# Linear-attention transformer block with top-2 mixture-of-experts feed-forward

A Trainium2 kernel in raw Bass, and a series of changes to it. Each change is traced through the code, then its result is given.

The sequence is cut into 16 steps of 128 tokens for four batches, and call `body(j, c)` on each engine issues the front of step c (projections, features, values, with the norm of step c+1), the back of step c-1 (scores, attention, state, most of the output), the last output block and the routing of step c-2 (`ro`) and the slot and scatter work of step c-3 (`sc`). The arguments `front` and `back` can switch one half of a call off, while `ro` and `sc` depend on neither. Most matrix operands are split into high and low 16-bit parts, the high part by ScalarE and the low part by VectorE or GpSimd. Buffers such as `xs`, `w1raw`, `kn` and the PSUM bank `pU` are reused from step to step, and only counted semaphores order the five queues. After the steps, the scattered rows are loaded by expert in tiles of 256 rows and sent through the expert layers.

## The inputs

The reference program's inputs, by name, type and shape:

~~~text
L0_attn_x: float32 [4, 2048, 256]
L0_attn_mask: int32 [4, 512]
L0_attn_Wq: float32 [256, 256]
L0_attn_bq: float32 [256]
L0_attn_Wk: float32 [256, 256]
L0_attn_bk: float32 [256]
L0_attn_Wv: float32 [256, 256]
L0_attn_bv: float32 [256]
L0_attn_Wo: float32 [256, 256]
L0_attn_bo: float32 [256]
L0_ffn_router_w: float32 [8, 256]
L0_ffn_w1: float32 [8, 512, 256]
L0_ffn_b1: float32 [8, 512]
L0_ffn_w2: float32 [8, 256, 512]
L0_ffn_b2: float32 [8, 256]
~~~

## The kernel

This version passes the check below. Parts that the changes do not touch are left out, as marked.

~~~python
import math
from contextlib import ExitStack
import concourse.bass as bass
from concourse import mybir
F32, F16, BF16 = mybir.dt.float32, mybir.dt.float16, mybir.dt.bfloat16
I32, U32 = mybir.dt.int32, mybir.dt.uint32
ACT = mybir.ActivationFunctionType
ALU = mybir.AluOpType
AX = mybir.AxisListType
P = 128
B, S, D = 4, 2048, 256
H, HD = 16, 16
E, F = 8, 512
T = B * S
C = 128
STEPS = S // C
KC = D // P
VC = HD + 1
HC = H // KC
PAIRS = H // 2
STACK = 3 * 2 * HD
FC = F // P
MT = 256
CAP = T + MT
NT = (2 * T + E * (MT - 1)) // MT
DUMMY = E * CAP
ROWS = DUMMY + E * MT
ROW = D + 4
TOKEN, PROB1, PROB2, FIRST = range(D, ROW)
WS = 16.0
QS = 0.5
EPS = 1e-5
DEN_EPS = 1e-6 * QS * QS
C_IDENT, C_IOTA8, C_CAPS, C_TRI8, C_TILES = 0, 128, 136, 144, 208
C_POW, C_LN, C_PAD, C_TOKEN, C_END = 280, 284, 285, 287, 287 + STEPS * B
H_TRI, H_ONES, H_END = 0, 128, 256
B_IDENT, B_MASK, B_BLOCK, B_END = 0, P, P + C, P + C + KC * HC * VC
def constants():
# ... lines 39 to 56 left out
    b[:, B_BLOCK:] = np.tile(np.repeat(p[:, None] // HD == np.arange(HC), VC, axis=1), (1, KC))
    return f, h, b
def build(nc, x, wqkvo, bqk, bv, bo, rw, w1, b1, w2, b2, cf, ch, cb, out):
    qk_dram = nc.dram_tensor("qk_parts", (2, 2, 4, P, B * C), F16, kind="Internal").ap()
    xg_dram = nc.dram_tensor("expert_in", (ROWS, ROW), F32, kind="Internal").ap()
    x_steps = x.rearrange("(b i p) d -> i p b d", b=B, p=C)
    out_steps = out[0:T].rearrange("(b i p) d -> i p b d", b=B, p=C)
    with ExitStack() as ctx:
        def sem(name):
            return ctx.enter_context(nc.semaphore(name))
        def sb(name, shape, dt, where=ctx):
            return where.enter_context(nc.sbuf_tensor(name, shape, dt))
        def ps(name):
            return ctx.enter_context(nc.psum_tensor(name, [P, 512], F32))
# ... lines 71 to 166 left out
        LOGITS, POS = KC * C, KC * C + B * E
        consts_in = sem("consts_in")
        cf_in = sem("cf_in")
        CONSTS = 16 * 7
# ... lines 171 to 202 left out
        TAB = 14
        RT = 11
        def front_of(j, c):
            return 2 * j + c, j + c // 2
        LOOP0, LOOP1 = 5, 15
        END = STEPS + 3
        def iterations(engine, body):
# ... lines 210 to 217 left out
            for c in range(LOOP1, END):
                body(0, c)
        def real(j, c):
            return not isinstance(j, int) or 0 <= c < STEPS
        xg_in = [sem("xg_in0"), sem("xg_in1")]
# ... lines 223 to 233 left out
        def tiles(engine, body, first=-2):
            for c in range(first, 2):
                body(0, c)
            with engine.Fori(0, (NT - 5) // 2) as j:
                for c in (2, 3):
                    body(j, c)
            for c in range(2 + (NT - 5) // 2 * 2, NT):
                body(0, c)
        def is_tile(j, c):
            return not isinstance(j, int) or 0 <= c < NT
        def feature_rows(m, par):
            return qf[:, par, m] if m < 2 else kf[:, m - 2]
        def carry_wait(engine):
            engine.sem_inc(passed[engine.engine], 1)
        block = ctx.enter_context(nc.Block())
        @block.sync
        def _(sp):
            sp.dma_start(xs[:], x_steps[0]).then_inc(x_in, 16)
            sp.dma_start(cfs[:], cf).then_inc(cf_in, 16)
            sp.dma_start(bqks[:], bqk).then_inc(consts_in, 16)
            sp.dma_start(chs[:], ch).then_inc(consts_in, 16)
            sp.dma_start(bvs[:], bv.partition_broadcast(P)).then_inc(consts_in, 16)
            sp.dma_start(bos[:], bo.partition_broadcast(P)).then_inc(consts_in, 16)
            sp.dma_start(rws[:], rw.rearrange("(k p) e -> p k e", p=P)).then_inc(consts_in, 16)
            sp.dma_start(b1s[:], b1).then_inc(consts_in, 16)
            sp.dma_start(w1raw[:], w1[:, 0:F]).then_inc(w1_in, 16)
            def body(j, c, front=True, back=True):
                i, _ = front_of(j, c)
                r, _ = front_of(j, c - 2)
                fr, ro, nx = front and real(j, c), real(j, c - 2), front and real(j, c + 1)
                if nx:
                    sp.wait_ge(xn_done, 4 * i + 4)
                    sp.dma_start(xs[:], x_steps[bass.ds(i + 1, 1)].rearrange("i p b d -> p (i b) d")).then_inc(x_in, 16)
                if ro:
                    sp.wait_ge(x1_done, 4 * r + 4)
                    sp.dma_start(out_steps[bass.ds(r, 1)].rearrange("i p b d -> p (i b) d"), x1[:]).then_inc(x1_out, 16)
                if fr:
                    par = c % 2
                    sp.dma_start(xr[:, par], x_steps[bass.ds(i, 1)].rearrange("i p b d -> p (i b) d")).then_inc(xr_in, 16)
                    sp.wait_ge(qk_hi, 4 * i + 4)
                    sp.wait_ge(qk_lo, 4 * i + 4)
                    if c >= 2:
# ... lines 276 to 279 left out
                    if c >= 2:
                        sp.wait_ge(sc_ps, 16 * (i - 1))
                    else:
                        sp.wait_ge(wsplit_lo, 4)
                        sp.wait_ge(qst_zero, 2)
                    rows = qk_dram[par].rearrange("h (t k) p n -> h t (k p) n", t=2)
                    for part in range(3):
                        src = rows[part // 2, 1].rearrange("(a r) n -> r a n", r=2 * HD)
                        sp.dma_start(kst[2 * HD * part:2 * HD * (part + 1), par], src).then_inc(stack_in[par], 16)
                        src = rows[part % 2, 0].rearrange("(a e d) n -> e d a n", e=2, d=HD)
                        for e in range(2):
                            r0 = 2 * HD * part + HD * e
                            sp.dma_start(qst[r0:r0 + HD, par, :, e], src[e]).then_inc(stack_in[par], 16)
                if fr and nx:
                    sp.wait_ge(w1_lo, i + 1)
                    sp.dma_start(w1raw[:], w1[:, bass.ds(i * F + F, F)]).then_inc(w1_in, 16)
                if c == 0:
                    sp.wait_ge(pads_set, 2)
                    for n in range(E):
                        sp.dma_start(xg_dram[DUMMY + n * MT:DUMMY + (n + 1) * MT].rearrange("(s p) d -> p s d", p=P),
                                     pads[:]).then_inc(pads_out, 16)
                    sp.dma_start(out[T:T + MT].rearrange("(s p) d -> p s d", p=P), pads[:, :, 0:D]).then_inc(pads_out, 16)
                if c == STEPS:
                    for n in range(W2Q):
                        sp.wait_ge(*((sc_ps, 16 * STEPS) if n < W2Q // 2 else (o_ps, 4 * STEPS)))
                        sp.dma_start(w2raw[:, n * W2E:(n + 1) * W2E].rearrange("p e f d -> p (e f d)"),
                                     w2[:, n * W2E * FC * D:(n + 1) * W2E * FC * D]).then_inc(w2_in[n], 16)
                    sp.wait_ge(u_ps, 4 * STEPS)
                    sp.dma_start(b2s[:].rearrange("p e d -> p (e d)"), b2.partition_broadcast(P)).then_inc(b2_in, 16)
            iterations(sp, body)
            sp.wait_ge(tail_done, 1)
            for e in range(E):
                row = sp.value_load(tails_i[0:1, e:e + 1], min_val=0, max_val=ROWS - MT)
                sp.dma_start(xg_dram[bass.ds(row, MT)].rearrange("(s p) d -> p s d", p=P), pads[:]).then_inc(tail_out, 16)
            sp.wait_ge(tab, TAB)
            sp.wait_ge(tail_out, 16 * E)
            sp.wait_ge(pads_out, 16 * (E + 1))
            for n in range(2):
                sp.wait_ge(scat_out[n], 128 * STEPS // 2)
            def load(j, c):
                t, th = front_of(j, c)
                if not is_tile(j, c):
                    return
                row = sp.value_load(table[0:1, 0, bass.ds(t, 1)], min_val=0, max_val=ROWS - MT)
                if c >= 2:
                    sp.wait_ge(gt_ps, t - 1)
                    sp.wait_ge(meta, t - 1)
                sp.dma_start(xg[:, c % 2], xg_dram[bass.ds(row, MT), :].rearrange("(s p) d -> p s d", p=P)).then_inc(xg_in[c % 2], 16)
            tiles(sp, load, 0)
        @block.tensor
        def _(pe):
            def split3(out, lhs, rhs, n, first=True):
                terms = [(a, b_, k) for a, b_ in ((0, 0), (0, 1), (1, 0)) for k in range(n)]
                for t, (a, b_, k) in enumerate(terms):
                    mm = nc.tensor.matmul(out, lhs(a, k), rhs(b_, k), start=(t == 0), stop=(t == len(terms) - 1))
                return mm
            def body(j, c, front=True, back=True):
                i, _ = front_of(j, c)
                s, _ = front_of(j, c - 1)
                r, _ = front_of(j, c - 2)
                q, _ = front_of(j, c - 3)
                fr, bk, ro, sc = front and real(j, c), back and real(j, c - 1), real(j, c - 2), real(j, c - 3)
                turn_k = front and real(j, c - 1)
                par, sp_ = c % 2, (c - 1) % 2
                first_s, first_r = c == 1, c == 2
                def x_transposes(k):
                    if k == 0:
                        pe.wait_ge(xn_done, 4 * i + 4)
                    if c >= 1:
                        pe.wait_ge(v_done, 2 * i - 1 + k)
                    for b in range(B):
                        mm = nc.tensor.transpose(pF[k][:, b * C:(b + 1) * C], xn[:, b, k * P:(k + 1) * P], ident)
                    mm.then_inc(xT_ps, 1)
                def project(m):
                    if m == 0:
                        pe.wait_ge(xT_lo, 2 * i + 2)
                        if c == 0:
                            pe.wait_ge(wsplit_lo, 4)
                    if m >= 2:
                        pe.wait_ge(qk_lin, 4 * i + m - 1)
                    w, k0 = m // 2, (m % 2) * P
                    split3(pF[m % 2][:], lambda a, k: was[:, a, w, k, k0:k0 + P], lambda a, k: xT[:, a, k], KC).then_inc(qk_ps, 1)
                def values(n):
                    pe.wait_ge(qk_lin, 4 * i + 3 + n)
                    for b in (2 * n, 2 * n + 1):
                        mm = split3(pF[n][:, (b % 2) * D:(b % 2 + 1) * D], lambda a, k: xT[:, a, k, b * C:(b + 1) * C],
                                    lambda a, k: was[:, a, 2, k], KC)
                    mm.then_inc(v_ps, 1)
                def k_rows(n):
                    if n == 0:
                        pe.wait_ge(qk_f, 4 * s + 4)
                        if not first_s:
                            pe.wait_ge(ut_done, 4 * s)
                    else:
                        pe.wait_ge(kn_done, 2 * s + 1)
                    for b in (2 * n, 2 * n + 1):
                        for k in range(KC):
                            c0 = (b % 2) * D + k * P
                            mm = nc.tensor.transpose(pU[:, c0:c0 + P], kf[:, k, b * C:(b + 1) * C], ident)
                    mm.then_inc(kn_ps, 1)
                def scores(b, n):
                    g = 16 * s + 4 * b + n
                    if b == n == 0:
                        pe.wait_ge(stack_in[sp_], 144 * (j + (c - 1) // 2 + 1))
                    if not (first_s and 4 * b + n < 2):
                        pe.wait_ge(sc_lo, g - 1)
                    o = pS[n % 2]
                    nc.tensor.matmul(o[:], ident16, mask16, start=True, stop=False, skip_group_check=True)
                    for e in range(2):
                        pr = 2 * n + e
                        mm = nc.tensor.matmul(o[:, e * 2 * C:(e + 1) * 2 * C], kst[0:STACK, sp_, pr, b * C:(b + 1) * C],
                                              qst[0:STACK, sp_, pr, :, b * C:(b + 1) * C], start=False, stop=(e == 1),
                                              skip_group_check=True)
                    mm.then_inc(sc_ps, 1)
# ... lines 394 to 419 left out
                def out_transpose(s, b):
                    g = 4 * s + b
                    pe.wait_ge(at_done, g + 1)
                    for k in range(KC):
                        mm = nc.tensor.transpose(pA[:, k * C:(k + 1) * C], at[:, k * P:(k + 1) * P], ident)
                    mm.then_inc(aT_ps, 1)
                def out_project(s, b):
                    g = 4 * s + b
                    pe.wait_ge(aT_lo, g + 1)
                    if not (first_s and b == 0):
                        pe.wait_ge(x1_done, g)
                    split3(pA[:, D:2 * D], lambda a, k: aT[:, a, k], lambda a, k: was[:, a, 3, k], KC).then_inc(wo_ps, 1)
# ... lines 432 to 439 left out
                def route_logits(b):
                    g = 4 * r + b
                    pe.wait_ge(xn2T_done, g + 1)
                    for k in range(KC):
                        mm = nc.tensor.matmul(pR[:, LOGITS + b * E:LOGITS + (b + 1) * E], xn2T[:, b % 2, k], rws[:, k],
                                              start=(k == 0), stop=(k == KC - 1))
                    mm.then_inc(lg_ps, 1)
                def route_positions():
                    pe.wait_ge(cnt_done, q + 1)
                    if c != 3:
                        pe.wait_ge(carry_done, q)
                    else:
                        pe.wait_ge(zero_set, 2)
                    o = pR[:, POS:POS + B * E]
# ... lines 454 to 457 left out
                                         cnt[:, 0:B - d].rearrange("p b e -> p (b e)"), start=False, stop=False,
                                         skip_group_check=True)
                    nc.tensor.matmul(o, chs[:, H_ONES:H_ONES + P], carry[:].unsqueeze(1).to_broadcast([P, B, E]), start=False,
                                     stop=True, skip_group_check=True).then_inc(pos_ps, 1)
                if fr:
                    x_transposes(0)
                    x_transposes(1)
                if bk:
                    scores(0, 0)
                if turn_k:
                    k_rows(0)
                if ro:
                    out_transpose(r, 3)
                if bk:
                    scores(0, 1)
                if sc:
                    route_positions()
                if c == STEPS + 1:
                    out_project(r, 3)
                    for b in range(B):
# ... lines 478 to 482 left out
                    project(0)
                if bk:
                    scores(0, 2)
                if ro:
                    out_project(r, 3)
                if fr:
                    project(1)
                if bk:
                    scores(0, 3)
                if turn_k:
                    k_rows(1)
                if bk:
                    scores(1, 0)
                if fr:
                    project(2)
                if bk:
                    attend(0)
                    scores(1, 1)
                if fr:
                    project(3)
                if bk:
# ... lines 504 to 543 left out
                if bk:
                    attend(3)
            pe.wait_ge(cf_in, 16)
            pe.wait_ge(consts_in, CONSTS)
            iterations(pe, body)
            pe.wait_ge(carry_done, STEPS)
            pe.wait_ge(slot_done, STEPS)
            nc.tensor.matmul(pR[:, 0:E], chs[:, H_ONES:H_ONES + P], carry[:], start=True, stop=True).then_inc(tot_ps, 1)
            def tile(j, c):
# ... lines 553 to 596 left out
        def _(act):
# ... lines 598 to 602 left out
            for w in range(4):
                nc.scalar.activation(was[:, 0, w], raw.rearrange("p (w k n) -> p w k n", w=4, k=KC)[:, w], ACT.Copy,
                                     scale=WS).then_inc(wsplit_hi, 1)
            act.wait_ge(cf_in, 16)
            act.wait_ge(consts_in, CONSTS)
            def body(j, c, front=True, back=True):
                i, _ = front_of(j, c)
                s, _ = front_of(j, c - 1)
                r, _ = front_of(j, c - 2)
                q, _ = front_of(j, c - 3)
                fr, bk, ro, sc = front and real(j, c), back and real(j, c - 1), real(j, c - 2), real(j, c - 3)
                turn_k = front and real(j, c - 1)
                par = c % 2
                def kn_rows(n):
                    act.wait_ge(kn_ps, 2 * s + 1 + n)
                    if c >= 2:
                        act.wait_ge(u_ps, 4 * s)
                    nc.scalar.activation(kn[:, 2 * n:2 * n + 2].rearrange("p b d -> p (b d)"), pU[:], ACT.Copy).then_inc(kn_done, 1)
                def score_hi(b, n):
                    g = 16 * s + 4 * b + n
                    act.wait_ge(sc_ps, g + 1)
                    if n == 0 and not (c == 1 and b < 2):
                        act.wait_ge(o_ps, 4 * s + b - 1)
                    nc.scalar.activation(ahl[:, b % 2, 0, n * 4 * C:(n + 1) * 4 * C], pS[n % 2][:], ACT.Relu).then_inc(sc_hi, 1)
                def x_hi(k):
                    act.wait_ge(xT_ps, 2 * i + k + 1)
                    if c >= 1:
                        act.wait_ge(v_ps, 2 * i)
                    nc.scalar.activation(xT[:, 0, k], pF[k][:], ACT.Copy).then_inc(xT_hi, 1)
                def feature_in(m):
                    act.wait_ge(qk_ps, 4 * i + m + 1)
                    if not (c == 0 and m < 2):
                        act.wait_ge(qk_f, 4 * i + m - 1)
                    e_, l_ = et[:, m % 2], lt[:, m % 2]
                    nc.scalar.activation(e_, pF[m % 2][:], ACT.Relu, bias=negb[:, m:m + 1], scale=-1.0 / WS).then_inc(qk_neg, 1)
                    nc.scalar.activation(l_, pF[m % 2][:], ACT.Relu, bias=linb[:, m:m + 1], scale=QS / WS).then_inc(qk_lin, 1)
                def feature_exp(m):
                    e_ = et[:, m % 2]
                    act.wait_ge(qk_neg, 8 * i + 2 * m + 1)
                    nc.scalar.activation(e_, e_, ACT.Exp, bias=cfs[:, C_LN:C_LN + 1], scale=-1.0).then_inc(qk_neg, 1)
                def feature(m):
                    feature_in(m)
                    feature_exp(m)
                def qk_high(m):
                    act.wait_ge(qk_f, 4 * i + m + 1)
                    if c >= 1:
                        act.wait_ge(qk_out, 16 * i)
                    nc.scalar.activation(qkhl[:, 0, m], feature_rows(m, par), ACT.Copy).then_inc(qk_hi, 1)
                def v_high():
                    act.wait_ge(v_done, 2 * i + 2)
                    if c >= 2:
                        act.wait_ge(o_ps, 4 * (i - 1))
                    nc.scalar.activation(vhl[:, par, 0].rearrange("p b n -> p (b n)"),
                                         v[:, par].rearrange("p b h c -> p (b h c)"), ACT.Copy).then_inc(v_hi, 1)
                def row_copy(b):
                    g = 4 * r + b
                    act.wait_ge(xn2T_ps, g + 1)
                    if not (c == 2 and b < 2):
                        act.wait_ge(lg_ps, g - 1)
                    nc.scalar.activation(xn2T[:, b % 2].rearrange("p k n -> p (k n)"), route_bank(c, b)[:, 0:KC * C],
                                         ACT.Copy).then_inc(xn2T_done, 1)
                def out_hi(s, b):
                    g = 4 * s + b
                    act.wait_ge(aT_ps, g + 1)
                    nc.scalar.activation(aT[:, 0].rearrange("p k n -> p (k n)"), pA[:, 0:KC * C], ACT.Copy).then_inc(aT_hi, 1)
                def w1_high():
                    act.wait_ge(w1_in, 16 * i + 16)
                    nc.scalar.activation(w1s[:, 0, bass.ds(i, 1)].rearrange("p i f -> p (i f)"), w1raw[:], ACT.Copy,
                                         scale=WS).then_inc(w1_hi, 1)
                if fr:
                    x_hi(0)
                    x_hi(1)
                if bk:
                    score_hi(0, 0)
                if turn_k:
                    kn_rows(0)
                if ro:
                    out_hi(r, 3)
                if bk:
                    score_hi(0, 1)
                if sc:
                    act.wait_ge(top_gap, q + 1)
                    nc.scalar.activation(pd[:, 1], pd[:, 0], ACT.Exp).then_inc(top_exp, 1)
                if c == STEPS + 1:
                    w2_high(0)
                    w2_high(1)
                if fr:
                    w1_high()
                    feature(0)
                if bk:
                    score_hi(0, 2)
                if fr:
                    feature(1)
                if bk:
                    score_hi(0, 3)
                if turn_k:
                    kn_rows(1)
                if fr:
                    qk_high(0)
                if bk:
                    score_hi(1, 0)
                if fr:
                    feature(2)
                    qk_high(1)
                if bk:
                    score_hi(1, 1)
                if bk:
                    out_hi(s, 0)
                if fr:
                    feature_in(3)
                if bk:
                    score_hi(1, 2)
                if ro:
                    row_copy(0)
                if fr:
                    feature_exp(3)
                if bk:
                    score_hi(1, 3)
                if fr:
                    qk_high(2)
                if ro:
                    row_copy(1)
                if bk:
                    score_hi(2, 0)
                if fr:
# ... lines 728 to 738 left out
                    score_hi(2, 3)
                if bk:
                    score_hi(3, 0)
                    score_hi(3, 1)
                    out_hi(s, 2)
                    score_hi(3, 2)
                    score_hi(3, 3)
                if fr:
                    v_high()
            def w2_high(n):
                act.wait_ge(w2_in[n], 16)
                nc.scalar.activation(w2s[:, 0, n * W2E:(n + 1) * W2E].rearrange("p e f d -> p (e f d)"),
                                     w2raw[:, n * W2E:(n + 1) * W2E].rearrange("p e f d -> p (e f d)"), ACT.Copy,
                                     scale=WS).then_inc(w2_hi, 1)
            iterations(act, body)
            for n in range(2, W2Q):
                w2_high(n)
            def tile(j, c):
                t, _ = front_of(j, c)
                if is_tile(j, c + 1):
                    p1 = (c + 1) % 2
                    e = act.value_load(table[0:1, 1, bass.ds(t + 1, 1)], min_val=0, max_val=E - 1)
                    if c + 1 >= 2:
                        act.wait_ge(g_lo, t)
                    for f in range(FC):
                        act.wait_ge(h_ps, 2 * t + 3 + f // 2)
                        nc.scalar.activation(g[:, p1, f], hidden[p1][f // 2][:, (f % 2) * MT:(f % 2 + 1) * MT], ACT.Gelu,
                                             bias=b1s[:, bass.ds(e * FC + f, 1)], scale=1.0 / WS).then_inc(gelu, 1)
                if is_tile(j, c + 2):
                    act.wait_ge(gt_ps, t + 3)
# ... lines 769 to 780 left out
        def _(dve):
            V = nc.vector
# ... lines 783 to 786 left out
            def norm_moments(i, st, mv, ve, sems):
                dve.wait_ge(sems[0], 4 * i + 4)
                carry_wait(dve)
                for b in range(B):
                    V.bn_aggr(mv[:, b], st[:, b]).then_inc(sems[1], 1)
                dve.wait_ge(sems[1], 4 * i + 4)
                V.tensor_scalar(ve[:], mv[:, :, 1], EPS, None, ALU.add).then_inc(sems[2], 1)
            def stats2(s, b):
                dve.wait_ge(x1_done, 4 * s + b + 1)
                V.bn_stats(st2[:, b], x1[:, b]).then_inc(ln2_st, 1)
            def norm1_stats(i, c):
                dve.wait_ge(x_in, 16 * i + 16)
                for b in range(B):
                    V.bn_stats(st1[:, b], xs[:, b]).then_inc(ln1_st, 1)
                norm_moments(i, st1, mv1, ve1, (ln1_st, ln1_mv, ln1_ve))
            def norm1_apply(i, c, half):
                if half == 0:
                    dve.wait_ge(ln1_rs, i + 1)
                    if c >= 1:
                        dve.wait_ge(xT_ps, 2 * i)
                for b in (2 * half, 2 * half + 1):
                    V.tensor_scalar(xn[:, b], xs[:, b], mv1[:, b, 0:1], rs1[:, b:b + 1], ALU.subtract, ALU.mult).then_inc(xn_done, 1)
            def body(j, c, front=True, back=True):
                i, _ = front_of(j, c)
# ... lines 811 to 816 left out
                def score_lo(b, n):
                    dve.wait_ge(sc_hi, 16 * s + 4 * b + n + 1)
                    cols = slice(n * 4 * C, (n + 1) * 4 * C)
                    V.scalar_tensor_tensor(ahl[:, b % 2, 1, cols], pS[n % 2][:], 0.0, ahl[:, b % 2, 0, cols], ALU.max,
                                           ALU.subtract).then_inc(sc_lo, 1)
                def x_lo(k):
                    dve.wait_ge(xT_hi, 2 * i + k + 1)
                    V.tensor_tensor(xT[:, 1, k], pF[k][:], xT[:, 0, k], ALU.subtract).then_inc(xT_lo, 1)
# ... lines 825 to 831 left out
                def attention(b):
                    g = 4 * s + b
                    dve.wait_ge(o_ps, g + 1)
                    o = pO[:, 0:H * VC].rearrange("p (h c) -> p h c", c=VC)
                    V.tensor_scalar(rden[:, 0], o[:, :, HD], DEN_EPS, None, ALU.add).then_inc(den_add, 1)
                    dve.wait_ge(den_add, g + 1)
                    V.reciprocal(rden[:, 1], rden[:, 0]).then_inc(den_rec, 1)
                    dve.wait_ge(den_rec, g + 1)
                    if not (c == 1 and b == 0):
                        dve.wait_ge(aT_ps, g)
                    V.tensor_tensor(at[:].rearrange("p (h c) -> p h c", c=HD), o[:, :, 0:HD],
                                    rden[:, 1].unsqueeze(2).to_broadcast([P, H, HD]), ALU.mult).then_inc(at_done, 1)
                def state_part(b):
                    g = 4 * s + b
                    dve.wait_ge(u_ps, g + 1)
                    if not (c == 1 and b == 0):
                        dve.wait_ge(state_new, g)
                    V.tensor_tensor(ut[:], pU[:, 0:KC * HC * VC], block_mask, ALU.mult).then_inc(ut_done, 1)
                def out_lo(s, b):
                    g = 4 * s + b
                    dve.wait_ge(aT_hi, g + 1)
                    V.tensor_tensor(aT[:, 1].rearrange("p k n -> p (k n)"), pA[:, 0:KC * C], aT[:, 0].rearrange("p k n -> p (k n)"),
                                    ALU.subtract).then_inc(aT_lo, 1)
# ... lines 855 to 864 left out
                def values(n):
                    dve.wait_ge(v_ps, 2 * i + 1 + n)
                    if c >= 2 and n == 0:
                        dve.wait_ge(u_ps, 4 * (i - 1))
                    V.scalar_tensor_tensor(v[:, par, 2 * n:2 * n + 2, :, 0:HD],
                                           pF[n][:].rearrange("p (b h c) -> p b h c", b=2, h=H), 1.0 / WS,
                                           bvs[:].rearrange("p (h c) -> p h c", h=H).unsqueeze(1).to_broadcast([P, 2, H, HD]),
                                           ALU.mult, ALU.add).then_inc(v_done, 1)
                links = [0]
                def link(step, ins):
                    links[0] = links[0] % RT + 1
                    ins.then_inc(rt, 1)
                    dve.wait_ge(rt, RT * step + links[0])
                def router():
                    links[0] = 0
                    dve.wait_ge(lg_ps, 4 * r + 4)
                    link(r, V.tensor_copy(lg[:].rearrange("p b e -> p (b e)"), pR[:, LOGITS:LOGITS + B * E]))
                    carry_wait(dve)
                    for b in range(B):
                        ins = V.max(mx[:, b], lg[:, b])
                    link(r, ins)
                    carry_wait(dve)
                    for b in range(B):
                        ins = V.max_index(ix[:, b], mx[:, b], lg[:, b])
                    V.tensor_tensor(pd[:, 0], mx[:, :, 1], mx[:, :, 0], ALU.subtract).then_inc(top_gap, 1)
                    link(r, ins)
                    link(r, V.tensor_copy(ixf[:], ix[:, :, 0:2]))
                    link(r, V.tensor_tensor(oh[:].rearrange("p b t e -> p (b t) e"),
                                            cfs[:, C_IOTA8:C_IOTA8 + E].unsqueeze(1).to_broadcast([P, 2 * B, E]),
                                            ixf[:].rearrange("p b t -> p (b t)").unsqueeze(2).to_broadcast([P, 2 * B, E]), ALU.is_equal))
                    V.tensor_tensor(cnt[:], oh[:, :, 0], oh[:, :, 1], ALU.add).then_inc(cnt_done, 1)
                def row_data():
                    links[0] = 5
                    V.tensor_copy(token_col[:, qp, :, TOKEN], cfs[:, bass.ds(q * B + C_TOKEN, B)])
                    V.tensor_copy(xn2[:, qp, :, FIRST], ixf[:, :, 0])
                    dve.wait_ge(top_exp, q + 1)
# ... lines 901 to 904 left out
                def router_slots():
                    dve.wait_ge(pos_ps, q + 1)
                    caps = cfs[:, C_CAPS:C_CAPS + E].unsqueeze(1).to_broadcast([P, B, E])
                    link(q, V.tensor_tensor(pos[:], pR[:, POS:POS + B * E].rearrange("p (b e) -> p b e", b=B), caps, ALU.add))
                    link(q, V.tensor_tensor(sel[:], oh[:], pos[:].unsqueeze(2).to_broadcast([P, B, 2, E]), ALU.mult))
# ... lines 910 to 915 left out
                        V.tensor_tensor(carry[:], carry[:], ctmp[:], ALU.add).then_inc(carry_done, 1)
                    assert links[0] == RT, links
                def w1_low():
                    dve.wait_ge(w1_hi, i + 1)
                    V.scalar_tensor_tensor(w1s[:, 1, bass.ds(i, 1)].rearrange("p i f -> p (i f)"), w1raw[:], WS,
                                           w1s[:, 0, bass.ds(i, 1)].rearrange("p i f -> p (i f)"), ALU.mult, ALU.subtract).then_inc(w1_lo, 1)
                if fr:
                    x_lo(0)
                    x_lo(1)
                if bk:
                    score_lo(0, 0)
                if ro:
                    out_lo(r, 3)
                if bk:
                    score_lo(0, 1)
                if sc:
                    row_data()
                    router_slots()
                if bk:
# ... lines 935 to 943 left out
                    state_part(0)
                if ro:
                    norm2_apply()
                if c == STEPS + 1:
                    w2_low(0)
                    w2_low(1)
                if bk:
                    score_lo(1, 1)
                    out_lo(s, 0)
                if fr:
                    w1_low()
                if bk:
                    score_lo(1, 2)
                    score_lo(1, 3)
                    residual(s, 0, sp_)
                if nx:
                    norm1_stats(i + 1, c + 1)
                if bk:
                    score_lo(2, 0)
# ... lines 963 to 967 left out
                if bk:
# ... lines 969 to 972 left out
                    score_lo(3, 0)
                if nx:
                    norm1_apply(i + 1, c + 1, 0)
                if bk:
                    attention(2)
# ... lines 978 to 980 left out
                    score_lo(3, 2)
                    residual(s, 2, sp_)
                    score_lo(3, 3)
                if nx:
                    norm1_apply(i + 1, c + 1, 1)
                if fr:
                    values(1)
                if ro:
                    router()
                if bk:
                    attention(3)
                    state_part(3)
                if c == 0:
                    for n in range(2):
                        V.tensor_copy(pads[:].bitcast(I32)[:, n, TOKEN:TOKEN + 1], cfs[:, C_PAD + n:C_PAD + n + 1]).then_inc(pads_set, 1)
            norm1_stats(0, 0)
            dve.wait_ge(cf_in, 16)
            dve.wait_ge(consts_in, CONSTS)
            V.tensor_scalar(negb[:], bqks[:], -1.0, None, ALU.mult).then_inc(bias_prep, 1)
            V.tensor_scalar(linb[:], bqks[:], QS, None, ALU.mult).then_inc(bias_prep, 1)
            raw = kst[:].bitcast(F32).rearrange("p a b c -> p (a b c)")[:, 0:4 * KC * D].rearrange("p (w k n) -> p w k n", w=4, k=KC)
            for half in range(2):
                norm1_apply(0, 0, half)
            for w in range(4):
                dve.wait_ge(wsplit_hi, w + 1)
                V.scalar_tensor_tensor(was[:, 1, w], raw[:, w], WS, was[:, 0, w], ALU.mult, ALU.subtract).then_inc(wsplit_lo, 1)
            V.memset(pads[:].rearrange("p s d -> p (s d)"), 0.0)
            def w2_low(n):
                dve.wait_ge(w2_hi, n + 1)
                lot = lambda x: x.rearrange("p e f d -> p (e f d)")
                V.scalar_tensor_tensor(lot(w2s[:, 1, n * W2E:(n + 1) * W2E]), lot(w2raw[:, n * W2E:(n + 1) * W2E]), WS,
                                       lot(w2s[:, 0, n * W2E:(n + 1) * W2E]), ALU.mult, ALU.subtract).then_inc(w2_lo, 1)
            iterations(dve, body)
            done = [0]
            def chain(ins):
                done[0] += 1
                ins.then_inc(tab, 1)
                dve.wait_ge(tab, done[0])
            dve.wait_ge(tot_ps, 1)
            caps = cfs[:, C_CAPS:C_CAPS + E]
            chain(V.tensor_copy(tiles_f[:, 0], pR[:, 0:E]))
            V.tensor_tensor(tails_i[:], tiles_f[0:1, 0], caps[0:1], ALU.add).then_inc(tail_done, 1)
# ... lines 1023 to 1026 left out
            chain(V.tensor_tensor(upto, mine.unsqueeze(1).to_broadcast([P, E, E]),
                                  cfs[:, C_TRI8:C_TRI8 + E * E].rearrange("p (a b) -> p a b", a=E), ALU.mult))
            chain(V.tensor_reduce(tiles_f[:, 2], upto, AX.X, ALU.add))
            number = cfs[:, C_TILES:C_TILES + NT]
            chain(V.tensor_tensor(past, number.unsqueeze(2).to_broadcast([P, NT, E]),
                                  tiles_f[:, 2].unsqueeze(1).to_broadcast([P, NT, E]), ALU.is_ge))
# ... lines 1033 to 1043 left out
            def tile(j, c):
# ... lines 1045 to 1066 left out
                if is_tile(j, c):
# ... lines 1068 to 1073 left out
                    V.scalar_tensor_tensor(yt[:, c % 2], y_bank[c % 2][:].rearrange("p (s d) -> p s d", s=2), 1.0 / WS,
                                           b2s[:, bass.ds(e, 1)].to_broadcast([P, 2, D]), ALU.mult, ALU.add).then_inc(y_biased, 1)
                    dve.wait_ge(y_biased, t + 1)
                    for s in range(MT // P):
# ... lines 1078 to 1081 left out
        def _(pool):
            G = nc.gpsimd
            pool.wait_ge(cf_in, 16)
            def rstd(i, ve, rs, made, done):
                pool.wait_ge(made, i + 1)
                G.tensor_tensor(rs[:], ve[:], cfs[:, C_POW:C_POW + B], ALU.pow).then_inc(done, 1)
            def add_bo(i, c):
                pool.wait_ge(xr_in, 16 * i + 16)
                G.tensor_tensor(xr[:, c % 2], xr[:, c % 2], bos[:].unsqueeze(1).to_broadcast([P, B, D]), ALU.add).then_inc(xr_done, 1)
            def body(j, c, front=True, back=True):
# ... lines 1092 to 1098 left out
                def feature(m):
                    pool.wait_ge(qk_neg, 8 * i + 2 * m + 2)
                    pool.wait_ge(qk_lin, 4 * i + m + 1)
                    if c >= 2 and m == 0:
                        pool.wait_ge(o_ps, 4 * (i - 1))
                    if c >= 1 and m == 2:
                        pool.wait_ge(kn_ps, 2 * i)
                    G.tensor_tensor(feature_rows(m, par), et[:, m % 2], lt[:, m % 2], ALU.add).then_inc(qk_f, 1)
                def low(m):
                    pool.wait_ge(qk_hi, 4 * i + m + 1)
                    G.tensor_tensor(qkhl[:, 1, m], feature_rows(m, par), qkhl[:, 0, m], ALU.subtract).then_inc(qk_lo, 1)
                def state_add(b):
                    g = 4 * s + b
                    pool.wait_ge(ut_done, g + 1)
                    pool.wait_ge(o_ps, g + 1)
                    sb_ = state[:, b].rearrange("p k n -> p (k n)")
                    G.tensor_tensor(sb_, sb_, ut[:], ALU.add).then_inc(state_new, 1)
                def scatter(b):
                    if b == 0:
                        pool.wait_ge(slot_done, q + 1)
                        carry_wait(pool)
                    for t in range(2):
                        G.indirect_dma_start(xg_dram, bass.IndirectOffsetOnAxis(ap=cur[:, qp, 2 * b + t:2 * b + t + 1], axis=0),
                                             xn2[:, qp, b], None).then_inc(scat_out[qp], 16)
                def v_low():
                    pool.wait_ge(v_hi, i + 1)
                    G.tensor_tensor(vhl[:, par, 1].rearrange("p b n -> p (b n)"), v[:, par].rearrange("p b h c -> p (b h c)"),
                                    vhl[:, par, 0].rearrange("p b n -> p (b n)"), ALU.subtract).then_inc(v_lo, 1)
                if fr:
                    feature(0)
                if ro:
                    rstd(r, ve2, rs2, ln2_ve, ln2_rs)
                if fr:
                    feature(1)
                    low(0)
                    feature(2)
                    low(1)
                if bk:
                    state_add(0)
                if fr:
                    feature(3)
                    low(2)
                    low(3)
                if nx:
                    rstd(i + 1, ve1, rs1, ln1_ve, ln1_rs)
                if sc:
                    scatter(0)
                if bk:
                    state_add(1)
                if sc:
                    scatter(1)
                if fr:
                    add_bo(i, c)
# ... lines 1152 to 1159 left out
                if bk:
                    state_add(3)
            rstd(0, ve1, rs1, ln1_ve, ln1_rs)
            for hf in range(2):
                G.memset(qst[:, hf].bitcast(F32).rearrange("p a b c -> p (a b c)"), 0.0).then_inc(qst_zero, 1)
            pool.wait_ge(consts_in, CONSTS)
            iterations(pool, body)
            def tile(j, c):
# ... lines 1168 to 1170 left out
                if c == 0:
                    pool.wait_ge(x1_out, 16 * STEPS)
                    pool.wait_ge(pads_out, 16 * (E + 1))
                else:
                    pool.wait_ge(added, 32 * t)
                pool.wait_ge(meta, t + 1)
                G.tensor_copy(to_token[:, c % 2], row_token[:, bass.ds(t, 1)].rearrange("p t s -> p (t s)")).then_inc(token_copy, 1)
                pool.wait_ge(token_copy, t + 1)
                pool.wait_ge(y_done, 2 * t + 2)
# ... lines 1180 to 1186 left out
def kernel(**inputs):
# ... lines 1188 to 1209 left out
    for name, val in data.items():
        arrays[name] = np.ascontiguousarray(val)
        args.append(nc.dram_tensor(name, arrays[name].shape, mybir.dt.from_np(arrays[name].dtype), kind="ExternalInput").ap())
    args.append(nc.dram_tensor("out", (T + MT, D), F32, kind="ExternalOutput").ap())
# ... lines 1214 to 1217 left out
~~~

## The check

Each version is built for the chip and then run in the instruction-level simulator with its race detector on. The run must end, and the outputs must be finite and agree with the reference within bounds. A version can fail by a data race (a PSUM bank conflict among them), a semaphore race, a deadlock, NaN or inf, wrong values, a read of memory that it has not written, or a refusal by the build. The simulator fills memory that was never written with NaN and refuses most reads of bytes that still belong to an earlier tile.

## Change 1, to the kernel above

~~~diff
--- before.py
+++ after.py
@@ -339,7 +339,6 @@
                 r, _ = front_of(j, c - 2)
                 q, _ = front_of(j, c - 3)
                 fr, bk, ro, sc = front and real(j, c), back and real(j, c - 1), real(j, c - 2), real(j, c - 3)
-                turn_k = front and real(j, c - 1)
                 par, sp_ = c % 2, (c - 1) % 2
                 first_s, first_r = c == 1, c == 2
                 def x_transposes(k):
@@ -464,7 +463,6 @@
                     x_transposes(1)
                 if bk:
                     scores(0, 0)
-                if turn_k:
                     k_rows(0)
                 if ro:
                     out_transpose(r, 3)
@@ -489,9 +487,7 @@
                     project(1)
                 if bk:
                     scores(0, 3)
-                if turn_k:
                     k_rows(1)
-                if bk:
                     scores(1, 0)
                 if fr:
                     project(2)
@@ -611,7 +607,6 @@
                 r, _ = front_of(j, c - 2)
                 q, _ = front_of(j, c - 3)
                 fr, bk, ro, sc = front and real(j, c), back and real(j, c - 1), real(j, c - 2), real(j, c - 3)
-                turn_k = front and real(j, c - 1)
                 par = c % 2
                 def kn_rows(n):
                     act.wait_ge(kn_ps, 2 * s + 1 + n)
@@ -674,7 +669,6 @@
                     x_hi(1)
                 if bk:
                     score_hi(0, 0)
-                if turn_k:
                     kn_rows(0)
                 if ro:
                     out_hi(r, 3)
@@ -695,7 +689,6 @@
                     feature(1)
                 if bk:
                     score_hi(0, 3)
-                if turn_k:
                     kn_rows(1)
                 if fr:
                     qk_high(0)
~~~

The change drops `turn_k` and puts `k_rows` on TensorE and `kn_rows` on ScalarE under `bk`, next to the score work. Two things are to be checked: whether `k_rows` and `kn_rows` still run once per step, in matching order, in every `body` call with `front` or `back` off, and whether GpSimd's `feature(2)` can always get its `kn_ps` count without a cycle of waits.

`turn_k` contains `front` and `bk` contains `back`, so they differ only in a call with one flag off. `ro` and `sc` contain neither and would repeat in a split step from `c == 2` on, and at `c == 0` `bk` is false, so the split step is `c == 1`. `kn_rows` guards `kn` by `u_ps`, the count `state_part` awaits under `bk`, so the front call, which held the rows, comes first. Both routines still run once and in matching order, but now in the back call.

At `c == 1` GpSimd's `feature(2)` waits for `kn_ps` 2. In the front call ScalarE reaches `qk_high(2)`, which waits for `qk_f` 7, and `feature(2)` is that seventh feature. ScalarE's queue is strict FIFO (the Trainium skill, "PSUM — Partial Sum Buffer"), so `score_hi(0, 0)` stays behind and `sc_lo` stays 0.

TensorE's back call issues `scores(0, 0)`, `k_rows(0)` and `scores(0, 1)`, then `scores(0, 2)` waits for `sc_lo` 1. `k_rows(1)` is behind it and `kn_ps` stays 1, which closes the circle.

Verdict: it deadlocks.

Result: the version deadlocked.

~~~text
DeadlockException: Deadlock detected!
simulate(): machine quiescent with 41 timeline(s) still parked — deadlock:
  core 0 I-6059: parked on SemWait { wait: SyncWait { sync_type: semaphore, id: 134, ant_name: Some("qk_f"), wait_mode: sem_ge_imm, wait_value: Some(7), wait_reg: None }, receive_overhead_ns: 4 }
  core 0 I-731: parked on DeviceAcquire { device: Engine { engine: PE, component: WAIT_STAGE }, role: OTHER, parts: DeviceParts { mask: 65535, mode: 0 } }
  core 0 I-731: parked on SemWait { wait: SyncWait { sync_type: semaphore, id: 148, ant_name: Some("sc_lo"), wait_mode: sem_ge_imm, wait_value: Some(1), wait_reg: None }, receive_overhead_ns: 29 }
  core 0 I-732: parked on DeviceAcquire { device: Engine { engine: PE, component: WAIT_STAGE }, role: OTHER, parts: DeviceParts { mask: 65535, mode: 0 } }
[cut]
~~~

## Change 2, to the kernel above

~~~diff
--- before.py
+++ after.py
@@ -674,18 +674,17 @@
                     x_hi(1)
                 if bk:
                     score_hi(0, 0)
-                if turn_k:
                     kn_rows(0)
                 if ro:
                     out_hi(r, 3)
+                if c == STEPS + 1:
+                    w2_high(0)
+                    w2_high(1)
                 if bk:
                     score_hi(0, 1)
                 if sc:
                     act.wait_ge(top_gap, q + 1)
                     nc.scalar.activation(pd[:, 1], pd[:, 0], ACT.Exp).then_inc(top_exp, 1)
-                if c == STEPS + 1:
-                    w2_high(0)
-                    w2_high(1)
                 if fr:
                     w1_high()
                     feature(0)
~~~

On ScalarE the change puts `kn_rows(0)` under `bk`, leaving `kn_rows(1)` under `turn_k`, and issues the two `w2_high` calls before the `top_exp` activation. Two things are to be checked: whether `w2_in[0]` and `w2_in[1]` can complete without ScalarE work that now follows, and whether `kn_rows(0)` always precedes `kn_rows(1)`, so that `k_rows(1)` gets its `kn_done`.

At `c == STEPS + 1` `w2_high(n)` waits for `w2_in[n]`, whose load the sync queue issues at `c == STEPS` after `sc_ps` 256 or `o_ps` 64. ScalarE is already past both counts: `score_hi(3, 3)` of step 15 waited for `sc_ps` 256, and `out_hi(r, 3)`, ahead of `w2_high`, waits for `aT_ps` 64, which follows `at_done` 64 and so `o_ps` 64. The loads need nothing from the `top_exp` activation, so this place holds.

`kn_rows(0)` now follows `back` and `kn_rows(1)` still follows `front`. `ro` and `sc` contain neither flag and `bk` is false at `c == 0`, so the one step that can be split is `c == 1`. Its front call comes first, because `state_part`, under `bk`, awaits the `u_ps` products for which `kn` is kept.

In that front call, with s = 0, ScalarE skips `kn_rows(0)` and stops in `kn_rows(1)` at `kn_ps` 2. TensorE's `k_rows(0)` makes `kn_ps` 1, and `k_rows(1)` waits for `kn_done` 1. That increment belongs to `kn_rows(0)`, in the back call behind the stopped `kn_rows(1)`. Each queue waits for the other.

Verdict: it deadlocks.

Result: the version deadlocked.

~~~text
DeadlockException: Deadlock detected!
simulate(): machine quiescent with 43 timeline(s) still parked — deadlock:
  core 0 I-6041: parked on SemWait { wait: SyncWait { sync_type: semaphore, id: 144, ant_name: Some("kn_ps"), wait_mode: sem_ge_imm, wait_value: Some(2), wait_reg: None }, receive_overhead_ns: 8 }
  core 0 I-6043: parked on DeviceAcquire { device: Engine { engine: Activation, component: WAIT_STAGE }, role: OTHER, parts: DeviceParts { mask: 65535, mode: 0 } }
  core 0 I-684: parked on DeviceAcquire { device: Engine { engine: PE, component: WAIT_STAGE }, role: OTHER, parts: DeviceParts { mask: 65535, mode: 0 } }
  core 0 I-684: parked on SemWait { wait: SyncWait { sync_type: semaphore, id: 145, ant_name: Some("kn_done"), wait_mode: sem_ge_imm, wait_value: Some(1), wait_reg: None }, receive_overhead_ns: 29 }
[cut]
~~~

## Change 3, to the kernel above

~~~diff
--- before.py
+++ after.py
@@ -293,7 +293,7 @@
                 if fr and nx:
                     sp.wait_ge(w1_lo, i + 1)
                     sp.dma_start(w1raw[:], w1[:, bass.ds(i * F + F, F)]).then_inc(w1_in, 16)
-                if c == 0:
+                if c == 2:
                     sp.wait_ge(pads_set, 2)
                     for n in range(E):
                         sp.dma_start(xg_dram[DUMMY + n * MT:DUMMY + (n + 1) * MT].rearrange("(s p) d -> p s d", p=P),
@@ -353,14 +353,16 @@
                 def project(m):
                     if m == 0:
                         pe.wait_ge(xT_lo, 2 * i + 2)
-                        if c == 0:
-                            pe.wait_ge(wsplit_lo, 4)
                     if m >= 2:
                         pe.wait_ge(qk_lin, 4 * i + m - 1)
                     w, k0 = m // 2, (m % 2) * P
+                    if c == 0 and m % 2 == 0:
+                        pe.wait_ge(wsplit_lo, w + 1)
                     split3(pF[m % 2][:], lambda a, k: was[:, a, w, k, k0:k0 + P], lambda a, k: xT[:, a, k], KC).then_inc(qk_ps, 1)
                 def values(n):
                     pe.wait_ge(qk_lin, 4 * i + 3 + n)
+                    if c == 0 and n == 0:
+                        pe.wait_ge(wsplit_lo, 4)
                     for b in (2 * n, 2 * n + 1):
                         mm = split3(pF[n][:, (b % 2) * D:(b % 2 + 1) * D], lambda a, k: xT[:, a, k, b * C:(b + 1) * C],
                                     lambda a, k: was[:, a, 2, k], KC)
@@ -686,8 +688,9 @@
                 if c == STEPS + 1:
                     w2_high(0)
                     w2_high(1)
-                if fr:
+                if fr and c >= 2:
                     w1_high()
+                if fr:
                     feature(0)
                 if bk:
                     score_hi(0, 2)
@@ -745,6 +748,8 @@
                     score_hi(3, 3)
                 if fr:
                     v_high()
+                if fr and c < 2:
+                    w1_high()
             def w2_high(n):
                 act.wait_ge(w2_in[n], 16)
                 nc.scalar.activation(w2s[:, 0, n * W2E:(n + 1) * W2E].rearrange("p e f d -> p (e f d)"),
@@ -922,6 +927,9 @@
                 if fr:
                     x_lo(0)
                     x_lo(1)
+                if c == 0:
+                    for w in range(1, 4):
+                        attention_weight(w)
                 if bk:
                     score_lo(0, 0)
                 if ro:
@@ -950,7 +958,7 @@
                 if bk:
                     score_lo(1, 1)
                     out_lo(s, 0)
-                if fr:
+                if fr and c >= 2:
                     w1_low()
                 if bk:
                     score_lo(1, 2)
@@ -987,6 +995,8 @@
                     values(1)
                 if ro:
                     router()
+                if fr and c < 2:
+                    w1_low()
                 if bk:
                     attention(3)
                     state_part(3)
@@ -994,16 +1004,17 @@
                     for n in range(2):
                         V.tensor_copy(pads[:].bitcast(I32)[:, n, TOKEN:TOKEN + 1], cfs[:, C_PAD + n:C_PAD + n + 1]).then_inc(pads_set, 1)
             norm1_stats(0, 0)
+            for half in range(2):
+                norm1_apply(0, 0, half)
             dve.wait_ge(cf_in, 16)
             dve.wait_ge(consts_in, CONSTS)
             V.tensor_scalar(negb[:], bqks[:], -1.0, None, ALU.mult).then_inc(bias_prep, 1)
             V.tensor_scalar(linb[:], bqks[:], QS, None, ALU.mult).then_inc(bias_prep, 1)
             raw = kst[:].bitcast(F32).rearrange("p a b c -> p (a b c)")[:, 0:4 * KC * D].rearrange("p (w k n) -> p w k n", w=4, k=KC)
-            for half in range(2):
-                norm1_apply(0, 0, half)
-            for w in range(4):
+            def attention_weight(w):
                 dve.wait_ge(wsplit_hi, w + 1)
                 V.scalar_tensor_tensor(was[:, 1, w], raw[:, w], WS, was[:, 0, w], ALU.mult, ALU.subtract).then_inc(wsplit_lo, 1)
+            attention_weight(0)
             V.memset(pads[:].rearrange("p s d -> p (s d)"), 0.0)
             def w2_low(n):
                 dve.wait_ge(w2_hi, n + 1)
@@ -1124,6 +1135,8 @@
                     pool.wait_ge(v_hi, i + 1)
                     G.tensor_tensor(vhl[:, par, 1].rearrange("p b n -> p (b n)"), v[:, par].rearrange("p b h c -> p (b h c)"),
                                     vhl[:, par, 0].rearrange("p b n -> p (b n)"), ALU.subtract).then_inc(v_lo, 1)
+                if nx and c < 2:
+                    rstd(i + 1, ve1, rs1, ln1_ve, ln1_rs)
                 if fr:
                     feature(0)
                 if ro:
@@ -1139,7 +1152,7 @@
                     feature(3)
                     low(2)
                     low(3)
-                if nx:
+                if nx and c >= 2:
                     rstd(i + 1, ve1, rs1, ln1_ve, ln1_rs)
                 if sc:
                     scatter(0)
~~~

The change reorders start-up: attention weights are split piecemeal with finer `wsplit_lo` waits, early `w1` splits and the pad stores come later, and `rstd` comes earlier on GpSimd. Two things are to be checked: whether every read of `was` and overwrite of `kst` follows the needed `wsplit_lo` count, and whether `rstd` ahead of `feature(0)` can get `ln1_ve` without work that waits on that feature.

`attention_weight(w)` waits for `wsplit_hi` w+1 and raises `wsplit_lo` to w+1, so that count covers both halves of weight w. `project(0)` waits for 1 and `project(2)` for 2, matching `m // 2`, and `project(1)` and `project(3)` follow them. `values(0)` waits for 4 before it reads weight 2, and `out_project` reads weight 3 from `c == 1` on, behind that wait. The sync queue waits for 4 before writing `kst`, whose bytes `raw` names. The splits at `c == 0` stand behind `x_lo` and wait for ScalarE's start-up, not for a projection, so every reader gets its count.

At `c == 0` `rstd` waits for `ln1_ve` 2. `norm1_stats(1)` needs `x_in` 32, whose load waits for start-up's `xn_done` 4, and `w1_low` now stands after `values(1)`, so the late `w1_high` cannot hold it.

`ro` and `sc` lack the flags, so only `c == 1` can be split. In its front call `score_lo` is off, `x_lo` needs `v_ps` 2 of step 0, and the `xs` load needs `xn_done` 8 and sync work of step 0. GpSimd's step 0 features stand ahead of this `rstd`, so no circle forms.

Verdict: it passes the check.

Result: the version passed the check.
